# A change to a kernel

A Trainium2 kernel in raw Bass. Each change is traced through the code before it is run; then its result is given, and at the end why.

## The inputs

From the reference program:

~~~python
kernel_name = 'mk_gnn_resnorm_d1_gnn_r8_cd21a1'
_drawn_inputs = setup_inputs
def setup_inputs(seed: int=0):
    np.random.seed(seed)
    _w = jnp.asarray
    def _rec_inputs():
        import jax
        import jax.numpy as jnp
        _gk = jax.random.key(seed)
        x = -0.000202 + 1 * jax.random.normal(jax.random.fold_in(_gk, 1), (6250, 128), jnp.float32)
        _s = jax.random.randint(jax.random.fold_in(_gk, 2), (100000,), 0, 6250, jnp.int32)
        _d = jax.random.randint(jax.random.fold_in(_gk, 3), (100000,), 0, 6250, jnp.int32)
        _loop = jnp.arange(6250, dtype=jnp.int32)
        src = jnp.concatenate([_s, _d, _loop])
        dst = jnp.concatenate([_d, _s, _loop])
        _o = jnp.argsort(dst, stable=True)
        src = src[_o]
        dst = dst[_o]
        edge_attr_128 = 2.93046e-05 + 1.00006 * jax.random.normal(jax.random.fold_in(_gk, 11), (206250, 128), jnp.float32)
        return (x, src, dst, edge_attr_128)
    x, src, dst, edge_attr_128 = _rec_inputs()
    def _L0_gnn_setup():
        import jax, jax.numpy as jnp
        import numpy as np
        N_NODES = 6250
        N_EDGES = 80000
        D_NODE = 128
        D_EDGE = 128
        IN_NF = D_NODE + D_EDGE
        H_NF = 256
        OUT_NF = 128
        key = jax.random.key(seed)
        k1, k2, k3, k4, k5, k6, k7 = jax.random.split(key, 7)
        node_feats = jax.random.normal(k1, (N_NODES, D_NODE), dtype=jnp.float32)
        edge_index = jax.random.randint(k2, (2, N_EDGES), 0, N_NODES, dtype=jnp.int64)
        edge_attr = jax.random.normal(k3, (N_EDGES, D_EDGE), dtype=jnp.float32)
        s1 = 1.0 / np.sqrt(IN_NF)
        s2 = 1.0 / np.sqrt(H_NF)
        W1 = jax.random.uniform(k4, (IN_NF, H_NF), jnp.float32, -s1, s1)
        b1 = jax.random.uniform(k5, (H_NF,), jnp.float32, -s1, s1)
        W2 = jax.random.uniform(k6, (H_NF, OUT_NF), jnp.float32, -s2, s2)
        b2 = jax.random.uniform(k7, (OUT_NF,), jnp.float32, -s2, s2)
        return {'node_feats': node_feats, 'edge_index': edge_index, 'edge_attr': edge_attr, 'W1': W1, 'b1': b1, 'W2': W2, 'b2': b2}
    _L0_gnn_all = _L0_gnn_setup()
    _L0_gnn_in = {k: v for k, v in _L0_gnn_all.items() if k in ('W1', 'b1', 'W2', 'b2')}
    del _L0_gnn_all
    return {'x': x, 'src': src, 'dst': dst, 'edge_attr_128': edge_attr_128, 'L0_gnn_W1': _L0_gnn_in['W1'], 'L0_gnn_b1': _L0_gnn_in['b1'], 'L0_gnn_W2': _L0_gnn_in['W2'], 'L0_gnn_b2': _L0_gnn_in['b2']}
def setup_inputs(seed=0):
    import zlib
    import numpy as np
    out = dict(_drawn_inputs(seed))
    spreads = {}
    factors = {'L0_gnn_b1': 4.203}
    for name, (base, spread) in spreads.items():
        noise = np.random.default_rng([zlib.crc32(name.encode()), seed]).standard_normal(out[name].shape)
        drawn = base * np.exp(spread * noise) if base else spread * noise
        out[name] = jnp.asarray(drawn.astype(out[name].dtype))
    for name, factor in factors.items():
        out[name] = (out[name] * factor).astype(out[name].dtype)
    return out
~~~

## The kernel

This version passes the check below. Parts that the changes do not touch are left out, as marked.

~~~python
import concourse.bass as bass
from concourse import mybir
from contextlib import ExitStack
def kernel_body(nc, x, src, edge_attr, w1, b1, w2, b2, out):
    f32, i32, bf16 = mybir.dt.float32, mybir.dt.int32, mybir.dt.bfloat16
    ALU = mybir.AluOpType
    ACT = mybir.ActivationFunctionType
    P = 128
    NODES, D = x.shape
    EDGES = edge_attr.shape[0]
    HID = w1.shape[1]
    EPS = 1e-5
    DMA = 16
    GT = 3
    GROUPS = 8
    U = GT * GROUPS
    LOADS = 4
    LT = U // LOADS
    STEPS = EDGES // (P * U)
    COLS = STEPS * U
    REST = EDGES - P * COLS
    RT = -(-REST // P)
    LAST = REST - P * (RT - 1)
    REST_GROUPS = [(0, GT), (GT, RT)]
    E = len(REST_GROUPS)
    assert GT < RT <= 2 * GT and COLS + RT <= (STEPS + 1) * U
    TABLES = 4
    REST_TABLES = [0, 0, 0, 1]
    FIRST_TABLES = [0, 1, 0, 1] + [(2, 0, 1)[u % 3] for u in range(U - 5)] + [3]
    LOOP_TABLES = [u % TABLES for u in range(U)]
    END_TABLES = [u % (TABLES - 1) for u in range(U)]
    ROWS = NODES + P
    SPLIT = 64
    assert ROWS <= SPLIT * 256 and U % (2 * LOADS) == 0 and len(REST_TABLES) == RT
    DW = D + 1
    NT = NODES // P
    NREST = NODES - P * NT
    QT = 4
    SLOTS = 4
    assert NT % (QT * SLOTS) == 0 and NT + 2 < STEPS and STEPS % 8 == 3 and D == P and HID == 2 * P
    TURNS = NT // (QT * SLOTS)
    CHUNKS = NT // QT + 1
    part_loads = DMA * (TABLES - 1)
    def tiles_of(c):
        return 1 if c == 0 else QT
    def tile_of(c):
        return NT if c == 0 else (c - 1) * QT
    before = [(REST_TABLES + FIRST_TABLES).count(r) for r in range(TABLES)]
    in_step = [LOOP_TABLES.count(r) for r in range(TABLES)]
    before_end = [before[r] + (STEPS - 2) * in_step[r] for r in range(TABLES)]
# ... lines 51 to 54 left out
    out_v = out[0:P * NT, :].rearrange("(p n) f -> p n f", p=P)
    tables = [nc.dram_tensor(f"table{r}", (ROWS, D), f32, kind="Internal").ap() for r in range(TABLES)]
    tables_v = [t[0:P * NT, :].rearrange("(p n) f -> p n f", p=P) for t in tables]
    ZW = ROWS // 6
    assert ROWS % 6 == 0 and (ROWS * D) // P == ROWS
    with ExitStack() as ctx:
        ctx.enter_context(nc.allow_non_contiguous_dma(reason="b1 as a column, src pieces"))
        def sb(name, shape, dt):
            return ctx.enter_context(nc.sbuf_tensor(name, shape, dt))
        def pb(name):
            return ctx.enter_context(nc.psum_tensor(name, [P, 512], f32))
        def sem(name):
            return ctx.enter_context(nc.semaphore(name))
# ... lines 68 to 86 left out
        zeros = sb("zeros", [P, ZW], f32)
# ... lines 88 to 93 left out
        bias = sb("bias", [1, D], f32)
# ... lines 95 to 98 left out
        y0 = sb("y0", [P, NT + 1, D], f32)
        early = sb("early", [P, NT + 1, D], f32)
        part = [sb(f"part{r}", [P, SLOTS, QT, D], f32) for r in range(TABLES - 1)]
        agg_t = sb("agg_t", [P, 2, QT * P], f32)
        z = sb("z", [P, 2, QT, D], f32)
        stats = sb("stats", [P, QT, 6], f32)
        mv = sb("mv", [P, 2, QT, 2], f32)
        std = sb("std", [P, 2, QT], f32)
        rstd = sb("rstd", [P, 2, QT], f32)
        shift = sb("shift", [P, 2, QT], f32)
        eps = sb("eps", [P, 1], f32)
        p_src = [pb("p_src0"), pb("p_src1")]
        p_sum = [pb("p_sum0"), pb("p_sum1")]
# ... lines 112 to 116 left out
        src_loaded = sem("src_loaded")
        rest_loaded = sem("rest_loaded")
        weights_loaded = sem("weights_loaded")
        x_rest_loaded = sem("x_rest_loaded")
        x_loaded = sem("x_loaded")
        data_loaded = [sem(f"data_loaded{q}") for q in range(LOADS)]
        table_zeroed = [sem(f"table_zeroed{r}") for r in range(TABLES)]
        zeros_ready = sem("zeros_ready")
        fills_ready = sem("fills_ready")
        consts_ready = sem("consts_ready")
# ... lines 127 to 150 left out
        y0_ready = sem("y0_ready")
        part_loaded = [sem(f"part_loaded{s}") for s in range(SLOTS)]
        early_loaded = sem("early_loaded")
        half_added = sem("half_added")
        agg_ready = sem("agg_ready")
        agg_t_done = sem("agg_t_done")
        agg_t_ready = sem("agg_t_ready")
        map_done = sem("map_done")
        z_ready = sem("z_ready")
        stats_ready = sem("stats_ready")
        rstd_ready = sem("rstd_ready")
        quarter_added = sem("quarter_added")
        moments_ready = sem("moments_ready")
        std_ready = sem("std_ready")
        scale_ready = sem("scale_ready")
        result_ready = sem("result_ready")
        stored = sem("stored")
        block = ctx.enter_context(nc.Block())
        @block.sync
        def _(sp):
            sp.dma_start(src_i[:, U:U + COLS], src_v).then_inc(src_loaded, DMA)
            sp.wait_ge(pool_fills, 1)
            sp.dma_start(src_i[:, 0:RT - 1],
                         src[P * COLS:EDGES - LAST].rearrange("(p c) -> p c", p=P)).then_inc(rest_loaded, DMA)
            sp.dma_start(src_i[0:LAST, RT - 1:RT],
                         src[EDGES - LAST:EDGES].rearrange("(p c) -> p c", p=LAST)).then_inc(rest_loaded, DMA)
            sp.wait_ge(fills_ready, 1)
            sp.dma_start(data_rest[:, 0:RT - 1, 0:D],
                         edge_attr[P * COLS:EDGES - LAST, :].rearrange("(p c) f -> p c f", p=P)
                         ).then_inc(data_rest_loaded, DMA)
            sp.dma_start(data_rest[0:LAST, RT - 1, 0:D],
                         edge_attr[EDGES - LAST:EDGES, :]).then_inc(data_rest_loaded, DMA)
            for q in range(LOADS):
                sp.dma_start(data[:, q * LT:(q + 1) * LT, 0:D],
                             edges_v[:, q * LT:(q + 1) * LT, :]).then_inc(data_loaded[q], DMA)
            sp.dma_start(w1_sb[:, :, :], w1.rearrange("(k p) h -> p k h", p=P)).then_inc(weights_loaded, DMA)
            sp.dma_start(w2_sb[:, :, :], w2.rearrange("(k p) h -> p k h", p=P)).then_inc(weights_loaded, DMA)
            sp.dma_start(b1_sb[:, :], b1.rearrange("(k p) -> p k", p=P)).then_inc(weights_loaded, DMA)
            sp.dma_start(b2_sb[:, :], b2.rearrange("(o f) -> o f", o=1)).then_inc(weights_loaded, DMA)
            sp.dma_start(x_rest[0:NREST, :], x[P * NT:NODES, :]).then_inc(x_rest_loaded, DMA)
            sp.dma_start(x_tile[:, :], x_v[:, 0, :]).then_inc(x_loaded, DMA)
            def load_edges(step):
                for q in range(LOADS):
                    sp.wait_ge(summed, step * GROUPS + (E + (q + 1) * GROUPS // LOADS))
                    sp.dma_start(data[:, q * LT:(q + 1) * LT, 0:D],
                                 edges_v[:, bass.ds(step * U + (U + q * LT), LT), :]
                                 ).then_inc(data_loaded[q], DMA)
# ... lines 198 to 206 left out
            sp.wait_ge(landed[out_of_use], DMA * table_total[out_of_use])
            sp.dma_start(early[:, NT, :], tables[out_of_use][P * NT:P * NT + P, :]).then_inc(early_loaded, DMA)
            for q in range(NT // QT):
                sp.wait_ge(landed[0], DMA * (before_end[0] + q // 2))
                sp.dma_start(early[:, q * QT:(q + 1) * QT, :], tables_v[out_of_use][:, q * QT:(q + 1) * QT, :]
                             ).then_inc(early_loaded, DMA)
            for r in range(TABLES - 1):
                sp.wait_ge(landed[r], DMA * table_total[r])
            for r in range(TABLES - 1):
                sp.dma_start(part[r][:, 0, 0, :], tables[r][P * NT:P * NT + P, :]).then_inc(part_loaded[0], DMA)
            def load_chunk(c, s):
                for r in range(TABLES - 1):
                    sp.dma_start(part[r][:, s, :, :], tables_v[r][:, bass.ds((c - 1) * QT, QT), :]
                                 ).then_inc(part_loaded[s], DMA)
            def store_chunk(c):
                sp.wait_ge(result_ready, c + 1)
                sp.dma_start(out_v[:, bass.ds((c - 1) * QT, QT), :], y0[:, bass.ds((c - 1) * QT, QT), :]
                             ).then_inc(stored, DMA)
            for c in range(1, SLOTS):
                load_chunk(c, c)
            sp.wait_ge(agg_t_done, 1)
            load_chunk(SLOTS, 0)
            sp.wait_ge(result_ready, 1)
            sp.dma_start(out[P * NT:NODES, :], y0[0:NREST, NT, :]).then_inc(stored, DMA)
            with sp.Fori(1, TURNS) as turn:
                for s in range(SLOTS):
                    c = turn * SLOTS + (s + 1)
                    sp.wait_ge(agg_t_done, c - (SLOTS - 1))
                    load_chunk(c, (s + 1) % SLOTS)
                    store_chunk(c - SLOTS)
            for c in range(CHUNKS - SLOTS, CHUNKS):
                store_chunk(c)
            sp.wait_ge(stored, DMA * CHUNKS)
        @block.gpsimd
        def _(pool):
            nc.gpsimd.iota(src_i[:, RT - 1:U], [[0, U - RT + 1]], base=NODES, channel_multiplier=1
                           ).then_inc(pool_fills, 1)
            nc.gpsimd.memset(ident_b[:, :], 0.0)
            nc.gpsimd.memset(pick_1[:, :], 0.0)
            nc.gpsimd.memset(ident[:, :], 0.0).then_inc(pool_step, 1)
            pool.wait_ge(pool_step, 1)
            nc.gpsimd.affine_select(out=pick_1[:, :], in_=pick_1[:, :], compare_op=ALU.not_equal, fill=1.0,
                                    base=0, pattern=[[-1, U]], channel_multiplier=1).then_inc(pool_step, 1)
            pool.wait_ge(pool_step, 2)
            nc.gpsimd.affine_select(out=pick_1[:, :], in_=pick_1[:, :], compare_op=ALU.not_equal, fill=1.0,
                                    base=-U, pattern=[[-1, U]], channel_multiplier=1).then_inc(pool_step, 1)
            nc.gpsimd.affine_select(out=ident_b[:, :], in_=ident_b[:, :], compare_op=ALU.not_equal, fill=1.0,
                                    base=0, pattern=[[-1, P]], channel_multiplier=1)
            nc.gpsimd.iota(spare_i[:, :], [[0, 1]], base=NODES, channel_multiplier=1)
            nc.gpsimd.iota(weight_i[:, :], [[0, 1]], base=(127 + 60) << 23, channel_multiplier=-(1 << 23))
            nc.gpsimd.iota(limit_i[:, :], [[0, 1]], base=((127 + 61) << 23) + (1 << 21),
                           channel_multiplier=-(1 << 23)).then_inc(consts_ready, 1)
            nc.gpsimd.affine_select(out=ident[:, :], in_=ident[:, :], compare_op=ALU.not_equal, fill=1.0,
                                    base=0, pattern=[[-1, P]], channel_multiplier=1).then_inc(ident_ready, 1)
            def scatter(slot, r, done, group_count):
                pool.wait_ge(table_zeroed[r], DMA)
                if group_count is not None:
                    pool.wait_ge(index_ready, group_count)
                if not (isinstance(done, int) and done == 0):
                    pool.wait_ge(landed[r], done)
                pool.indirect_dma_start(
                    out=tables[r][:, :], out_offset=bass.IndirectOffsetOnAxis(ap=index[:, slot:slot + 1], axis=0),
                    in_=sums[:, slot // GT, slot % GT, 0:D], in_offset=None,
                    compute_op=ALU.add).then_inc(landed[r], DMA)
            for t, r in enumerate(REST_TABLES):
                scatter(U + t, r, DMA * REST_TABLES[:t].count(r), t // GT + 1 if t % GT == 0 else None)
            for u, r in enumerate(FIRST_TABLES):
                scatter(u, r, DMA * (REST_TABLES + FIRST_TABLES[:u]).count(r),
                        E + u // GT + 1 if u % GT == 0 else None)
            landed_count = [pool.alloc_register(f"landed_count{r}") for r in range(TABLES)]
            index_count = pool.alloc_register("index_count")
            for r in range(TABLES):
                pool.reg_mov(landed_count[r], DMA * (before[r] - 1))
            pool.reg_mov(index_count, E + GROUPS)
            assert all(n > 0 for n in before)
            with pool.Fori(1, STEPS - 1) as step:
                for u, r in enumerate(LOOP_TABLES):
                    pool.reg_add(landed_count[r], landed_count[r], DMA)
                    if u % GT == 0:
                        pool.reg_add(index_count, index_count, 1)
                    scatter(u, r, landed_count[r], index_count if u % GT == 0 else None)
            for u, r in enumerate(END_TABLES):
                scatter(u, r, DMA * (before_end[r] + END_TABLES[:u].count(r)),
                        E + (STEPS - 1) * GROUPS + u // GT + 1 if u % GT == 0 else None)
            def add_half(s, n, loads):
                pool.wait_ge(part_loaded[s], loads)
                nc.gpsimd.tensor_tensor(out=part[1][:, s, 0:n, :], in0=part[1][:, s, 0:n, :],
                                        in1=part[2][:, s, 0:n, :], op=ALU.add).then_inc(half_added, 1)
            for c in range(SLOTS):
                add_half(c, tiles_of(c), part_loads)
            with pool.Fori(1, TURNS) as turn:
                for s in range(SLOTS):
                    add_half(s, QT, turn * part_loads + part_loads)
            add_half(0, QT, part_loads * (TURNS + 1))
        @block.scalar
        def _(act):
            act.wait_ge(zeros_ready, 1)
            act.wait_ge(src_loaded, DMA)
            for r in range(TABLES):
                act.dma_start(tables[r].rearrange("a f -> (a f)").rearrange("(p b c) -> p b c", p=P, b=6),
                              zeros[:, :].unsqueeze(1).to_broadcast([P, 6, ZW])).then_inc(table_zeroed[r], DMA)
            act.wait_ge(pool_step, 3)
            nc.scalar.copy(pick[:, :, :], pick_1[:, :].unsqueeze(2).to_broadcast([2 * U, U, P])).then_inc(pick_ready, 1)
            def copy_prep(first, i, count):
                act.wait_ge(prep_done, count)
                nc.scalar.copy(hilo_t[:, bass.ds(first, 4), :],
                               p_prep[i][0:2 * U, :].rearrange("p (b c) -> p b c", c=P)).then_inc(prep_copied, 1)
            copy_prep(0, 0, 1)
            def take_sums(slot, bank, tiles, count):
                act.wait_ge(summed, count)
                nc.scalar.copy(sums[:, slot, 0:tiles, :], p_sum[bank][:, 0:tiles * DW].rearrange(
                    "p (t c) -> p t c", c=DW)).then_inc(sums_ready, 1)
# ... lines 319 to 322 left out
            with act.Fori(0, STEPS // 8) as turn:
                for i in range(2):
                    copy_prep(turn * 8 + (4 + 4 * i), 1 - i, turn * 2 + (i + 2))
            act.wait_ge(w1_t_done, 1)
            nc.scalar.copy(w1_t[:, :, :], p_xt[:, :].rearrange("p (b c) -> p b c", c=P)).then_inc(w1_t_ready, 1)
            act.wait_ge(wab_done, 1)
            nc.scalar.copy(wab[:, :, :], p_y[:, 0:2 * D].rearrange("p (b c) -> p b c", c=D))
            nc.scalar.copy(bias[:, :], p_y[0:1, 2 * D:3 * D]).then_inc(wab_ready, 1)
            def copy_x_t(n):
                act.wait_ge(x_t_done, n + 1)
                act.wait_ge(y_done, n)
                nc.scalar.copy(x_t[:, :], p_xt[:, 0:P]).then_inc(x_t_ready, 1)
            copy_x_t(0)
            def steps(step, slot_landed, node):
                for k in range(GROUPS):
                    for u in range(k * GT, (k + 1) * GT):
                        act.wait_ge(*slot_landed(u))
                    take_sums(k, k % 2, GT, step * GROUPS + (E + k + 1))
                    if node and k == 1:
                        copy_x_t(step)
            def after_first(u):
                r = FIRST_TABLES[u]
                return landed[r], DMA * (REST_TABLES + FIRST_TABLES[:u + 1]).count(r)
            def after(step):
                def slot_landed(u):
                    r = LOOP_TABLES[u]
                    return landed[r], (step - 2) * (DMA * in_step[r]) + DMA * (
                        before[r] + LOOP_TABLES[:u + 1].count(r))
                return slot_landed
# ... lines 352 to 356 left out
            steps(STEPS - 1, after(STEPS - 1), False)
            def copy_agg_t(s, n, count):
                act.wait_ge(agg_t_done, count + 1)
                if not (isinstance(count, int) and count < 2):
                    act.wait_ge(map_done, count - 1)
                nc.scalar.copy(agg_t[:, s % 2, 0:n * P], p_prep[s % 2][:, 0:n * P]).then_inc(agg_t_ready, 1)
            def root(s, n, count):
                act.wait_ge(moments_ready, count + 1)
                nc.scalar.activation(std[:, s % 2, 0:n], mv[:, s % 2, 0:n, 1], ACT.Sqrt, bias=eps[:, :]
                                     ).then_inc(std_ready, 1)
            def normalise(c, s, n, tile):
                act.wait_ge(scale_ready, c + 1)
                for t in range(n):
                    last = nc.scalar.activation(y0[:, bass.ds(tile + t, 1), :].rearrange("p n f -> p (n f)"),
                                                z[:, s % 2, t, :], ACT.Identity,
                                                bias=shift[:, s % 2, t:t + 1], scale=rstd[:, s % 2, t:t + 1])
                last.then_inc(result_ready, 1)
            for c in range(SLOTS):
                copy_agg_t(c, tiles_of(c), c)
                if c >= 1:
                    root(c - 1, tiles_of(c - 1), c - 1)
                if c >= 2:
                    normalise(c - 2, c - 2, tiles_of(c - 2), tile_of(c - 2))
            with act.Fori(1, TURNS) as turn:
                for s in range(SLOTS):
                    c = turn * SLOTS + s
                    copy_agg_t(s, QT, c)
                    root((s - 1) % SLOTS, QT, c - 1)
                    normalise(c - 2, (s - 2) % SLOTS, QT, (c - 3) * QT)
            copy_agg_t(0, QT, CHUNKS - 1)
            root(SLOTS - 1, QT, CHUNKS - 2)
            normalise(CHUNKS - 3, SLOTS - 2, QT, tile_of(CHUNKS - 3))
            root(0, QT, CHUNKS - 1)
            normalise(CHUNKS - 2, SLOTS - 1, QT, tile_of(CHUNKS - 2))
            normalise(CHUNKS - 1, 0, QT, tile_of(CHUNKS - 1))
        @block.vector
        def _(dve):
            nc.vector.memset(zeros[:, :], 0.0).then_inc(zeros_ready, 1)
            nc.vector.memset(data_rest[:, RT - 1, :], 0.0)
            nc.vector.memset(x_rest[:, :], 0.0).then_inc(fills_ready, 1)
            nc.vector.memset(ones[:, :], 1.0)
            nc.vector.memset(eps[:, :], EPS)
            dve.wait_ge(src_loaded, DMA)
            dve.wait_ge(rest_loaded, 2 * DMA)
            for i, (b0, b1_) in enumerate(((0, 4), (4, STEPS + 1))):
                c0, c1 = b0 * U, b1_ * U
                hi = src_hi[:, c0:c1]
                nc.vector.tensor_scalar(hi, src_i[:, c0:c1], -SPLIT, None, ALU.bitwise_and).then_inc(dve_step, 1)
                nc.vector.tensor_copy(src_f[:, c0:c1], src_i[:, c0:c1])
                dve.wait_ge(dve_step, i + 1)
                hi = hi.rearrange("p (b w) -> p b w", w=U)
                nc.vector.tensor_copy(hilo[:, b0:b1_, 0, :], hi)
                nc.vector.tensor_tensor(hilo[:, b0:b1_, 1, :], src_i[:, c0:c1].rearrange("p (b w) -> p b w", w=U),
                                        hi, ALU.subtract).then_inc(hilo_ready, 1)
                if i == 0:
                    dve.wait_ge(consts_ready, 1)
                    nc.vector.tensor_copy(spare_f[:, :], spare_i[:, :])
                    nc.vector.tensor_copy(data_rest[:, :, D:DW], weight.unsqueeze(1).to_broadcast([P, RT, 1]))
                    nc.vector.tensor_copy(data[:, :, D:DW], weight.unsqueeze(1).to_broadcast([P, U, 1])
                                          ).then_inc(weights_ready, 1)
            dve.wait_ge(weights_ready, 1)
            dve.wait_ge(hilo_ready, 2)
            def compare(k, tiles, col, group):
                dve.wait_ge(src_spread, group + 1)
                if not (isinstance(group, int) and group < 2):
                    dve.wait_ge(summed, group - 1)
                nc.vector.tensor_tensor(
                    same[:, k % 2, 0:tiles, :], p_src[k % 2][:, 0:tiles * P].rearrange("p (t c) -> p t c", c=P),
                    src_f[:, bass.ds(col, tiles)].unsqueeze(2).to_broadcast([P, tiles, P]), ALU.is_equal
                ).then_inc(same_ready, 1)
            def rows(k, tiles, col, group):
                dve.wait_ge(sums_ready, group + 1)
                nc.vector.tensor_scalar(flag[:, k % 2, 0:tiles], sums[:, k, 0:tiles, D], limit, spare_f[:, :],
                                        ALU.is_gt, ALU.mult).then_inc(flag_ready, 1)
                dve.wait_ge(flag_ready, group + 1)
                nc.vector.tensor_tensor(index[:, k * GT:k * GT + tiles], flag[:, k % 2, 0:tiles],
                                        src_f[:, bass.ds(col, tiles)], ALU.max).then_inc(index_ready, 1)
            def add_y0(n, tile, x_used):
                dve.wait_ge(y_done, n + 1)
                nc.vector.tensor_tensor(y0[:, bass.ds(tile, 1), :].rearrange("p n f -> p (n f)"),
                                        p_y[:, 0:D], x_used[:, :], ALU.add).then_inc(y0_ready, 1)
            for e, (t0, t1) in enumerate(REST_GROUPS):
                compare(GROUPS + e, t1 - t0, t0, e)
# ... lines 440 to 442 left out
            def steps(step, node):
                for k in range(GROUPS):
                    compare(k, GT, step * U + (U + k * GT), step * GROUPS + (E + k))
                    if k:
                        rows(k - 1, GT, step * U + (U + (k - 1) * GT), step * GROUPS + (E + k - 1))
                    if node and k == 5:
                        add_y0(step, step - 1, x_tile)
                rows(GROUPS - 1, GT, step * U + (U + (GROUPS - 1) * GT), step * GROUPS + (E + GROUPS - 1))
# ... lines 451 to 453 left out
                steps(step, True)
            with dve.Fori(NT + 1, STEPS) as step:
                steps(step, False)
            dve.wait_ge(early_loaded, DMA * (NT // QT + 1))
            def add_parts(c, s, n, loads, tile):
                dve.wait_ge(part_loaded[s], loads)
                nc.vector.tensor_tensor(part[0][:, s, 0:n, :], part[0][:, s, 0:n, :], early[:, bass.ds(tile, n), :],
                                        ALU.add).then_inc(quarter_added, 1)
                dve.wait_ge(quarter_added, c + 1)
                dve.wait_ge(half_added, c + 1)
                nc.vector.tensor_tensor(part[0][:, s, 0:n, :], part[0][:, s, 0:n, :], part[1][:, s, 0:n, :],
                                        ALU.add).then_inc(agg_ready, 1)
            def moments(c, s, n, tile):
                dve.wait_ge(map_done, c + 1)
                if not (isinstance(c, int) and c < 2):
                    dve.wait_ge(result_ready, c - 1)
                nc.vector.tensor_tensor(z[:, s % 2, 0:n, :], p_src[s % 2][:, 0:n * D].rearrange(
                    "p (t c) -> p t c", c=D), y0[:, bass.ds(tile, n), :], ALU.add).then_inc(z_ready, 1)
                dve.wait_ge(z_ready, c + 1)
                for t in range(n):
                    last = nc.vector.bn_stats(stats[:, t, :], z[:, s % 2, t, :])
                last.then_inc(stats_ready, 1)
            def aggregate(c, s, n):
                for t in range(n):
                    last = nc.vector.bn_aggr(mv[:, s % 2, t, :], stats[:, t, :])
                last.then_inc(moments_ready, 1)
            def scales(c, s, n):
                dve.wait_ge(std_ready, c + 1)
                dve.wait_ge(stats_ready, min(c + 2, CHUNKS) if isinstance(c, int) else c + 2)
                nc.vector.reciprocal(rstd[:, s % 2, 0:n], std[:, s % 2, 0:n]).then_inc(rstd_ready, 1)
                if not (isinstance(c, int) and c + 1 == CHUNKS):
                    aggregate(c + 1, (s + 1) % SLOTS, tiles_of(c + 1) if isinstance(c, int) else QT)
                dve.wait_ge(rstd_ready, c + 1)
                nc.vector.scalar_tensor_tensor(shift[:, s % 2, 0:n], mv[:, s % 2, 0:n, 0], -1.0, rstd[:, s % 2, 0:n],
                                               ALU.mult, ALU.mult).then_inc(scale_ready, 1)
            for c in range(SLOTS):
                add_parts(c, c, tiles_of(c), part_loads, tile_of(c))
                if c >= 1:
                    moments(c - 1, c - 1, tiles_of(c - 1), tile_of(c - 1))
                if c == 1:
                    dve.wait_ge(stats_ready, 1)
                    aggregate(0, 0, tiles_of(0))
                if c >= 2:
                    scales(c - 2, c - 2, tiles_of(c - 2))
            with dve.Fori(1, TURNS) as turn:
                for s in range(SLOTS):
                    c = turn * SLOTS + s
                    add_parts(c, s, QT, turn * part_loads + part_loads, (c - 1) * QT)
                    moments(c - 1, (s - 1) % SLOTS, QT, (c - 2) * QT)
                    scales(c - 2, (s - 2) % SLOTS, QT)
            add_parts(CHUNKS - 1, 0, QT, part_loads * (TURNS + 1), tile_of(CHUNKS - 1))
            moments(CHUNKS - 2, SLOTS - 1, QT, tile_of(CHUNKS - 2))
            scales(CHUNKS - 3, SLOTS - 2, QT)
            moments(CHUNKS - 1, 0, QT, tile_of(CHUNKS - 1))
            scales(CHUNKS - 2, SLOTS - 1, QT)
            scales(CHUNKS - 1, 0, QT)
        @block.tensor
        def _(pe):
            pe.wait_ge(consts_ready, 1)
            pe.wait_ge(hilo_ready, 1)
            def prepare(first, i):
                for b in range(4):
                    last = nc.tensor.matmul(
                        p_prep[i][0:2 * U, b * P:(b + 1) * P],
                        lhsT=hilo[:, bass.ds(first + b, 1), :, :].rearrange("p b h u -> p (b h u)"),
                        rhs=ident_b[:, :], start=True, stop=True)
                last.then_inc(prep_done, 1)
            prepare(0, 0)
            def turn_x(n, x_used):
                nc.tensor.transpose(p_xt[:, 0:P], x_used[:, :], ident[:, :]).then_inc(x_t_done, 1)
            def map_x(n):
                pe.wait_ge(x_t_ready, n + 1)
                pe.wait_ge(y0_ready, n)
                nc.tensor.matmul(p_y[:, 0:D], lhsT=x_t[:, :], rhs=wab[:, 0, :], start=True, stop=False)
                nc.tensor.matmul(p_y[:, 0:D], lhsT=ones[:, :], rhs=bias[:, :], start=False, stop=True
                                 ).then_inc(y_done, 1)
            pe.wait_ge(prep_copied, 1)
            pe.wait_ge(pick_ready, 1)
            def spread(k, tiles, block_at):
                for t in range(tiles):
                    last = nc.tensor.matmul(
                        p_src[k % 2][:, t * P:(t + 1) * P],
                        lhsT=pick[:, k * GT + t, :],
                        rhs=hilo_t[:, bass.ds(block_at, 1), :].rearrange("q b j -> q (b j)"), start=True, stop=True)
                last.then_inc(src_spread, 1)
            def add_up(k, tiles, rows_of, group):
                pe.wait_ge(same_ready, group + 1)
                if not (isinstance(group, int) and group < 2):
                    pe.wait_ge(sums_ready, group - 1)
                for t in range(tiles):
                    last = nc.tensor.matmul(p_sum[k % 2][:, t * DW:(t + 1) * DW], lhsT=same[:, k % 2, t, :],
                                            rhs=rows_of[:, t, :], start=True, stop=True)
                last.then_inc(summed, 1)
# ... lines 547 to 555 left out
            def steps(step, node):
                for k in range(GROUPS):
                    group = step * GROUPS + (E + k)
                    if k == 0:
                        spread(0, GT, step + 1)
                    if k + 1 < GROUPS:
                        spread(k + 1, GT, step + 1)
                    if k % (GROUPS // LOADS) == 0:
                        pe.wait_ge(data_loaded[k // (GROUPS // LOADS)], step * DMA + DMA)
                    add_up(k, GT, data[:, k * GT:(k + 1) * GT, :], group)
                    if node and k == 0:
                        pe.wait_ge(x_loaded, step * DMA)
                        turn_x(step, x_tile)
                    if node and k == 3:
                        map_x(step)
# ... lines 571 to 602 left out
            pe.wait_ge(same_ready, STEPS * GROUPS + E)
            def map_chunk(c, s, n):
                pe.wait_ge(agg_ready, c + 1)
                if not (isinstance(c, int) and c < 2):
                    pe.wait_ge(agg_t_ready, c - 1)
                for t in range(n):
                    last = nc.tensor.transpose(p_prep[s % 2][:, t * P:(t + 1) * P], part[0][:, s, t, :], ident[:, :])
                last.then_inc(agg_t_done, 1)
                pe.wait_ge(agg_t_ready, c + 1)
                if not (isinstance(c, int) and c < 2):
                    pe.wait_ge(z_ready, c - 1)
                for t in range(n):
                    last = nc.tensor.matmul(p_src[s % 2][:, t * D:(t + 1) * D],
                                            lhsT=agg_t[:, s % 2, t * P:(t + 1) * P], rhs=wab[:, 1, :],
                                            start=True, stop=True)
                last.then_inc(map_done, 1)
            for c in range(SLOTS):
                map_chunk(c, c, tiles_of(c))
            with pe.Fori(1, TURNS) as turn:
                for s in range(SLOTS):
                    map_chunk(turn * SLOTS + s, s, QT)
            map_chunk(CHUNKS - 1, 0, QT)
_INS = ['x', 'src', 'edge_attr_128', 'L0_gnn_W1', 'L0_gnn_b1', 'L0_gnn_W2', 'L0_gnn_b2']
def kernel(**inputs):
    import numpy as _np
    import concourse.bacc as _bacc
    from concourse import mybir as _mybir
    from concourse.bass_utils import run_bass_kernel_spmd as _run
    nc = _bacc.Bacc("TRN2", target_bir_lowering=False, num_devices=1)
    arrays, args = {}, []
    for name in _INS:
        a = _np.ascontiguousarray(inputs[name])
        arrays[f"in_{name}_dram"] = a
        args.append(nc.dram_tensor(f"in_{name}_dram", a.shape, _mybir.dt.from_np(a.dtype), kind="ExternalInput").ap())
    args.append(nc.dram_tensor("out_0_dram", inputs["x"].shape, _mybir.dt.float32, kind="ExternalOutput").ap())
    kernel_body(nc, *args)
    r = _run(nc, [arrays], core_ids=[0])
    return r.results[0]["out_0_dram"]
~~~

## The check

Each version is built for the chip and then run in the instruction-level simulator with its race detector on. The run must end, and the outputs must be finite and agree with the reference within bounds. A version can fail by a data race, a semaphore race, a deadlock, NaN or inf, wrong values, a read of memory that it has not written, or a refusal by the build. The simulator fills memory that was never written with NaN and refuses most reads of bytes that still belong to an earlier tile.

## Change 1, to the kernel above

~~~diff
--- before.py
+++ after.py
@@ -42,9 +42,7 @@
     CHUNKS = NT // QT + 1
     part_loads = DMA * (TABLES - 1)
     def tiles_of(c):
-        return 1 if c == 0 else QT
-    def tile_of(c):
-        return NT if c == 0 else (c - 1) * QT
+        return 1 if c == CHUNKS - 1 else QT
     before = [(REST_TABLES + FIRST_TABLES).count(r) for r in range(TABLES)]
     in_step = [LOOP_TABLES.count(r) for r in range(TABLES)]
     before_end = [before[r] + (STEPS - 2) * in_step[r] for r in range(TABLES)]
@@ -55,8 +53,9 @@
     out_v = out[0:P * NT, :].rearrange("(p n) f -> p n f", p=P)
     tables = [nc.dram_tensor(f"table{r}", (ROWS, D), f32, kind="Internal").ap() for r in range(TABLES)]
     tables_v = [t[0:P * NT, :].rearrange("(p n) f -> p n f", p=P) for t in tables]
-    ZW = ROWS // 6
-    assert ROWS % 6 == 0 and (ROWS * D) // P == ROWS
+    ZP = 6
+    ZW = ROWS // ZP
+    assert ROWS % ZP == 0 and (ROWS * D) // P == ROWS
     with ExitStack() as ctx:
         ctx.enter_context(nc.allow_non_contiguous_dma(reason="b1 as a column, src pieces"))
         def sb(name, shape, dt):
@@ -100,12 +99,12 @@
         early = sb("early", [P, NT + 1, D], f32)
         part = [sb(f"part{r}", [P, SLOTS, QT, D], f32) for r in range(TABLES - 1)]
         agg_t = sb("agg_t", [P, 2, QT * P], f32)
-        z = sb("z", [P, 2, QT, D], f32)
+        z = sb("z", [P, SLOTS, QT, D], f32)
         stats = sb("stats", [P, QT, 6], f32)
-        mv = sb("mv", [P, 2, QT, 2], f32)
-        std = sb("std", [P, 2, QT], f32)
-        rstd = sb("rstd", [P, 2, QT], f32)
-        shift = sb("shift", [P, 2, QT], f32)
+        mv = sb("mv", [P, SLOTS, QT, 2], f32)
+        std = sb("std", [P, SLOTS, QT], f32)
+        rstd = sb("rstd", [P, SLOTS, QT], f32)
+        shift = sb("shift", [P, SLOTS, QT], f32)
         eps = sb("eps", [P, 1], f32)
         p_src = [pb("p_src0"), pb("p_src1")]
         p_sum = [pb("p_sum0"), pb("p_sum1")]
@@ -151,6 +150,7 @@
         y0_ready = sem("y0_ready")
         part_loaded = [sem(f"part_loaded{s}") for s in range(SLOTS)]
         early_loaded = sem("early_loaded")
+        two_added = sem("two_added")
         half_added = sem("half_added")
         agg_ready = sem("agg_ready")
         agg_t_done = sem("agg_t_done")
@@ -159,7 +159,6 @@
         z_ready = sem("z_ready")
         stats_ready = sem("stats_ready")
         rstd_ready = sem("rstd_ready")
-        quarter_added = sem("quarter_added")
         moments_ready = sem("moments_ready")
         std_ready = sem("std_ready")
         scale_ready = sem("scale_ready")
@@ -180,15 +179,31 @@
                          ).then_inc(data_rest_loaded, DMA)
             sp.dma_start(data_rest[0:LAST, RT - 1, 0:D],
                          edge_attr[EDGES - LAST:EDGES, :]).then_inc(data_rest_loaded, DMA)
-            for q in range(LOADS):
+            sp.wait_ge(zeros_ready, 1)
+            def zero(r, piece):
+                if piece >= 2:
+                    sp.wait_ge(table_zeroed[r], DMA * (piece - 1))
+                sp.dma_start(tables[r].rearrange("a f -> (a f)").rearrange("(p b c) -> p b c", p=P, b=ZP)[:, piece, :],
+                             zeros[:, :]).then_inc(table_zeroed[r], DMA)
+            def first_load(q):
                 sp.dma_start(data[:, q * LT:(q + 1) * LT, 0:D],
                              edges_v[:, q * LT:(q + 1) * LT, :]).then_inc(data_loaded[q], DMA)
+            for piece in range(ZP):
+                zero(0, piece)
+            first_load(0)
+            for piece in range(ZP):
+                zero(1, piece)
+                if piece % 2 and piece // 2 + 1 < LOADS:
+                    first_load(piece // 2 + 1)
             sp.dma_start(w1_sb[:, :, :], w1.rearrange("(k p) h -> p k h", p=P)).then_inc(weights_loaded, DMA)
             sp.dma_start(w2_sb[:, :, :], w2.rearrange("(k p) h -> p k h", p=P)).then_inc(weights_loaded, DMA)
             sp.dma_start(b1_sb[:, :], b1.rearrange("(k p) -> p k", p=P)).then_inc(weights_loaded, DMA)
             sp.dma_start(b2_sb[:, :], b2.rearrange("(o f) -> o f", o=1)).then_inc(weights_loaded, DMA)
             sp.dma_start(x_rest[0:NREST, :], x[P * NT:NODES, :]).then_inc(x_rest_loaded, DMA)
             sp.dma_start(x_tile[:, :], x_v[:, 0, :]).then_inc(x_loaded, DMA)
+            for r in range(2, TABLES):
+                for piece in range(ZP):
+                    zero(r, piece)
             def load_edges(step):
                 for q in range(LOADS):
                     sp.wait_ge(summed, step * GROUPS + (E + (q + 1) * GROUPS // LOADS))
@@ -212,30 +227,29 @@
                              ).then_inc(early_loaded, DMA)
             for r in range(TABLES - 1):
                 sp.wait_ge(landed[r], DMA * table_total[r])
-            for r in range(TABLES - 1):
-                sp.dma_start(part[r][:, 0, 0, :], tables[r][P * NT:P * NT + P, :]).then_inc(part_loaded[0], DMA)
             def load_chunk(c, s):
                 for r in range(TABLES - 1):
-                    sp.dma_start(part[r][:, s, :, :], tables_v[r][:, bass.ds((c - 1) * QT, QT), :]
+                    sp.dma_start(part[r][:, s, :, :], tables_v[r][:, bass.ds(c * QT, QT), :]
                                  ).then_inc(part_loaded[s], DMA)
             def store_chunk(c):
                 sp.wait_ge(result_ready, c + 1)
-                sp.dma_start(out_v[:, bass.ds((c - 1) * QT, QT), :], y0[:, bass.ds((c - 1) * QT, QT), :]
+                sp.dma_start(out_v[:, bass.ds(c * QT, QT), :], y0[:, bass.ds(c * QT, QT), :]
                              ).then_inc(stored, DMA)
-            for c in range(1, SLOTS):
+            for c in range(SLOTS):
                 load_chunk(c, c)
-            sp.wait_ge(agg_t_done, 1)
-            load_chunk(SLOTS, 0)
-            sp.wait_ge(result_ready, 1)
-            sp.dma_start(out[P * NT:NODES, :], y0[0:NREST, NT, :]).then_inc(stored, DMA)
             with sp.Fori(1, TURNS) as turn:
                 for s in range(SLOTS):
-                    c = turn * SLOTS + (s + 1)
+                    c = turn * SLOTS + s
                     sp.wait_ge(agg_t_done, c - (SLOTS - 1))
-                    load_chunk(c, (s + 1) % SLOTS)
+                    load_chunk(c, s)
                     store_chunk(c - SLOTS)
-            for c in range(CHUNKS - SLOTS, CHUNKS):
+            sp.wait_ge(agg_t_done, CHUNKS - SLOTS)
+            for r in range(TABLES - 1):
+                sp.dma_start(part[r][:, 0, 0, :], tables[r][P * NT:P * NT + P, :]).then_inc(part_loaded[0], DMA)
+            for c in range(CHUNKS - 1 - SLOTS, CHUNKS - 1):
                 store_chunk(c)
+            sp.wait_ge(result_ready, CHUNKS)
+            sp.dma_start(out[P * NT:NODES, :], y0[0:NREST, NT, :]).then_inc(stored, DMA)
             sp.wait_ge(stored, DMA * CHUNKS)
         @block.gpsimd
         def _(pool):
@@ -259,7 +273,7 @@
             nc.gpsimd.affine_select(out=ident[:, :], in_=ident[:, :], compare_op=ALU.not_equal, fill=1.0,
                                     base=0, pattern=[[-1, P]], channel_multiplier=1).then_inc(ident_ready, 1)
             def scatter(slot, r, done, group_count):
-                pool.wait_ge(table_zeroed[r], DMA)
+                pool.wait_ge(table_zeroed[r], DMA * ZP)
                 if group_count is not None:
                     pool.wait_ge(index_ready, group_count)
                 if not (isinstance(done, int) and done == 0):
@@ -288,23 +302,19 @@
             for u, r in enumerate(END_TABLES):
                 scatter(u, r, DMA * (before_end[r] + END_TABLES[:u].count(r)),
                         E + (STEPS - 1) * GROUPS + u // GT + 1 if u % GT == 0 else None)
-            def add_half(s, n, loads):
-                pool.wait_ge(part_loaded[s], loads)
+            pool.wait_ge(early_loaded, DMA * CHUNKS)
+            for c in range(CHUNKS):
+                s, n = c % SLOTS, tiles_of(c)
+                pool.wait_ge(part_loaded[s], part_loads * (c // SLOTS + 1))
                 nc.gpsimd.tensor_tensor(out=part[1][:, s, 0:n, :], in0=part[1][:, s, 0:n, :],
-                                        in1=part[2][:, s, 0:n, :], op=ALU.add).then_inc(half_added, 1)
-            for c in range(SLOTS):
-                add_half(c, tiles_of(c), part_loads)
-            with pool.Fori(1, TURNS) as turn:
-                for s in range(SLOTS):
-                    add_half(s, QT, turn * part_loads + part_loads)
-            add_half(0, QT, part_loads * (TURNS + 1))
+                                        in1=part[2][:, s, 0:n, :], op=ALU.add).then_inc(two_added, 1)
+                pool.wait_ge(two_added, c + 1)
+                nc.gpsimd.tensor_tensor(out=part[1][:, s, 0:n, :], in0=part[1][:, s, 0:n, :],
+                                        in1=early[:, c * QT:c * QT + n, :], op=ALU.add).then_inc(half_added, 1)
         @block.scalar
         def _(act):
-            act.wait_ge(zeros_ready, 1)
-            act.wait_ge(src_loaded, DMA)
-            for r in range(TABLES):
-                act.dma_start(tables[r].rearrange("a f -> (a f)").rearrange("(p b c) -> p b c", p=P, b=6),
-                              zeros[:, :].unsqueeze(1).to_broadcast([P, 6, ZW])).then_inc(table_zeroed[r], DMA)
+            act.wait_ge(fills_ready, 2)
+            nc.scalar.activation(std[:, 0, 0:1], eps[:, :], ACT.Sqrt)
             act.wait_ge(pool_step, 3)
             nc.scalar.copy(pick[:, :, :], pick_1[:, :].unsqueeze(2).to_broadcast([2 * U, U, P])).then_inc(pick_ready, 1)
             def copy_prep(first, i, count):
@@ -362,40 +372,40 @@
                 nc.scalar.copy(agg_t[:, s % 2, 0:n * P], p_prep[s % 2][:, 0:n * P]).then_inc(agg_t_ready, 1)
             def root(s, n, count):
                 act.wait_ge(moments_ready, count + 1)
-                nc.scalar.activation(std[:, s % 2, 0:n], mv[:, s % 2, 0:n, 1], ACT.Sqrt, bias=eps[:, :]
+                nc.scalar.activation(std[:, s, 0:n], mv[:, s, 0:n, 1], ACT.Sqrt, bias=eps[:, :]
                                      ).then_inc(std_ready, 1)
             def normalise(c, s, n, tile):
                 act.wait_ge(scale_ready, c + 1)
                 for t in range(n):
                     last = nc.scalar.activation(y0[:, bass.ds(tile + t, 1), :].rearrange("p n f -> p (n f)"),
-                                                z[:, s % 2, t, :], ACT.Identity,
-                                                bias=shift[:, s % 2, t:t + 1], scale=rstd[:, s % 2, t:t + 1])
+                                                z[:, s, t, :], ACT.Identity,
+                                                bias=shift[:, s, t:t + 1], scale=rstd[:, s, t:t + 1])
                 last.then_inc(result_ready, 1)
             for c in range(SLOTS):
                 copy_agg_t(c, tiles_of(c), c)
                 if c >= 1:
                     root(c - 1, tiles_of(c - 1), c - 1)
                 if c >= 2:
-                    normalise(c - 2, c - 2, tiles_of(c - 2), tile_of(c - 2))
+                    normalise(c - 2, c - 2, tiles_of(c - 2), (c - 2) * QT)
             with act.Fori(1, TURNS) as turn:
                 for s in range(SLOTS):
                     c = turn * SLOTS + s
                     copy_agg_t(s, QT, c)
                     root((s - 1) % SLOTS, QT, c - 1)
-                    normalise(c - 2, (s - 2) % SLOTS, QT, (c - 3) * QT)
-            copy_agg_t(0, QT, CHUNKS - 1)
+                    normalise(c - 2, (s - 2) % SLOTS, QT, (c - 2) * QT)
+            copy_agg_t(0, 1, CHUNKS - 1)
             root(SLOTS - 1, QT, CHUNKS - 2)
-            normalise(CHUNKS - 3, SLOTS - 2, QT, tile_of(CHUNKS - 3))
-            root(0, QT, CHUNKS - 1)
-            normalise(CHUNKS - 2, SLOTS - 1, QT, tile_of(CHUNKS - 2))
-            normalise(CHUNKS - 1, 0, QT, tile_of(CHUNKS - 1))
+            normalise(CHUNKS - 3, SLOTS - 2, QT, NT - 2 * QT)
+            root(0, 1, CHUNKS - 1)
+            normalise(CHUNKS - 2, SLOTS - 1, QT, NT - QT)
+            normalise(CHUNKS - 1, 0, 1, NT)
         @block.vector
         def _(dve):
             nc.vector.memset(zeros[:, :], 0.0).then_inc(zeros_ready, 1)
             nc.vector.memset(data_rest[:, RT - 1, :], 0.0)
             nc.vector.memset(x_rest[:, :], 0.0).then_inc(fills_ready, 1)
             nc.vector.memset(ones[:, :], 1.0)
-            nc.vector.memset(eps[:, :], EPS)
+            nc.vector.memset(eps[:, :], EPS).then_inc(fills_ready, 1)
             dve.wait_ge(src_loaded, DMA)
             dve.wait_ge(rest_loaded, 2 * DMA)
             for i, (b0, b1_) in enumerate(((0, 4), (4, STEPS + 1))):
@@ -454,42 +464,38 @@
                 steps(step, True)
             with dve.Fori(NT + 1, STEPS) as step:
                 steps(step, False)
-            dve.wait_ge(early_loaded, DMA * (NT // QT + 1))
-            def add_parts(c, s, n, loads, tile):
+            def add_parts(c, s, n, loads):
                 dve.wait_ge(part_loaded[s], loads)
-                nc.vector.tensor_tensor(part[0][:, s, 0:n, :], part[0][:, s, 0:n, :], early[:, bass.ds(tile, n), :],
-                                        ALU.add).then_inc(quarter_added, 1)
-                dve.wait_ge(quarter_added, c + 1)
                 dve.wait_ge(half_added, c + 1)
                 nc.vector.tensor_tensor(part[0][:, s, 0:n, :], part[0][:, s, 0:n, :], part[1][:, s, 0:n, :],
                                         ALU.add).then_inc(agg_ready, 1)
             def moments(c, s, n, tile):
                 dve.wait_ge(map_done, c + 1)
-                if not (isinstance(c, int) and c < 2):
-                    dve.wait_ge(result_ready, c - 1)
-                nc.vector.tensor_tensor(z[:, s % 2, 0:n, :], p_src[s % 2][:, 0:n * D].rearrange(
+                if not (isinstance(c, int) and c < SLOTS):
+                    dve.wait_ge(result_ready, c - (SLOTS - 1))
+                nc.vector.tensor_tensor(z[:, s, 0:n, :], p_src[s % 2][:, 0:n * D].rearrange(
                     "p (t c) -> p t c", c=D), y0[:, bass.ds(tile, n), :], ALU.add).then_inc(z_ready, 1)
                 dve.wait_ge(z_ready, c + 1)
                 for t in range(n):
-                    last = nc.vector.bn_stats(stats[:, t, :], z[:, s % 2, t, :])
+                    last = nc.vector.bn_stats(stats[:, t, :], z[:, s, t, :])
                 last.then_inc(stats_ready, 1)
             def aggregate(c, s, n):
                 for t in range(n):
-                    last = nc.vector.bn_aggr(mv[:, s % 2, t, :], stats[:, t, :])
+                    last = nc.vector.bn_aggr(mv[:, s, t, :], stats[:, t, :])
                 last.then_inc(moments_ready, 1)
             def scales(c, s, n):
                 dve.wait_ge(std_ready, c + 1)
                 dve.wait_ge(stats_ready, min(c + 2, CHUNKS) if isinstance(c, int) else c + 2)
-                nc.vector.reciprocal(rstd[:, s % 2, 0:n], std[:, s % 2, 0:n]).then_inc(rstd_ready, 1)
+                nc.vector.reciprocal(rstd[:, s, 0:n], std[:, s, 0:n]).then_inc(rstd_ready, 1)
                 if not (isinstance(c, int) and c + 1 == CHUNKS):
                     aggregate(c + 1, (s + 1) % SLOTS, tiles_of(c + 1) if isinstance(c, int) else QT)
                 dve.wait_ge(rstd_ready, c + 1)
-                nc.vector.scalar_tensor_tensor(shift[:, s % 2, 0:n], mv[:, s % 2, 0:n, 0], -1.0, rstd[:, s % 2, 0:n],
+                nc.vector.scalar_tensor_tensor(shift[:, s, 0:n], mv[:, s, 0:n, 0], -1.0, rstd[:, s, 0:n],
                                                ALU.mult, ALU.mult).then_inc(scale_ready, 1)
             for c in range(SLOTS):
-                add_parts(c, c, tiles_of(c), part_loads, tile_of(c))
+                add_parts(c, c, tiles_of(c), part_loads)
                 if c >= 1:
-                    moments(c - 1, c - 1, tiles_of(c - 1), tile_of(c - 1))
+                    moments(c - 1, c - 1, tiles_of(c - 1), (c - 1) * QT)
                 if c == 1:
                     dve.wait_ge(stats_ready, 1)
                     aggregate(0, 0, tiles_of(0))
@@ -498,15 +504,15 @@
             with dve.Fori(1, TURNS) as turn:
                 for s in range(SLOTS):
                     c = turn * SLOTS + s
-                    add_parts(c, s, QT, turn * part_loads + part_loads, (c - 1) * QT)
-                    moments(c - 1, (s - 1) % SLOTS, QT, (c - 2) * QT)
+                    add_parts(c, s, QT, turn * part_loads + part_loads)
+                    moments(c - 1, (s - 1) % SLOTS, QT, (c - 1) * QT)
                     scales(c - 2, (s - 2) % SLOTS, QT)
-            add_parts(CHUNKS - 1, 0, QT, part_loads * (TURNS + 1), tile_of(CHUNKS - 1))
-            moments(CHUNKS - 2, SLOTS - 1, QT, tile_of(CHUNKS - 2))
+            add_parts(CHUNKS - 1, 0, 1, part_loads * (TURNS + 1))
+            moments(CHUNKS - 2, SLOTS - 1, QT, NT - QT)
             scales(CHUNKS - 3, SLOTS - 2, QT)
-            moments(CHUNKS - 1, 0, QT, tile_of(CHUNKS - 1))
+            moments(CHUNKS - 1, 0, 1, NT)
             scales(CHUNKS - 2, SLOTS - 1, QT)
-            scales(CHUNKS - 1, 0, QT)
+            scales(CHUNKS - 1, 0, 1)
         @block.tensor
         def _(pe):
             pe.wait_ge(consts_ready, 1)
@@ -621,7 +627,7 @@
             with pe.Fori(1, TURNS) as turn:
                 for s in range(SLOTS):
                     map_chunk(turn * SLOTS + s, s, QT)
-            map_chunk(CHUNKS - 1, 0, QT)
+            map_chunk(CHUNKS - 1, 0, 1)
 _INS = ['x', 'src', 'edge_attr_128', 'L0_gnn_W1', 'L0_gnn_b1', 'L0_gnn_W2', 'L0_gnn_b2']
 def kernel(**inputs):
     import numpy as _np
~~~

### Trace

1. Hunks, in order.
   - `tiles_of` gives 1 for `CHUNKS - 1` instead of chunk 0, and `tile_of` goes.
   - `ZP = 6` names the zeroing pieces.
   - `z`, `mv`, `std`, `rstd` and `shift` go from 2 slots to `SLOTS`.
   - Semaphore `two_added` comes, `quarter_added` goes.
   - SP zeroes the tables in 24 DMAs on `table_zeroed[r]`, mixed with the first loads.
   - SP chunk loads and stores use tile `c * QT`; the remainder chunk moves to the end.
   - GpSimd waits for `DMA * ZP`, then adds part 2 and `early` into `part[1]`.
   - ScalarE loses the zeroing DMAs, gains a warm-up Sqrt, and indexes by `s`.
   - VectorE increments `fills_ready` twice, drops the `early` add, and changes its `result_ready` wait.
   - TensorE's last chunk has one tile.

2. Constants. NODES 6250 gives NT = 48 and NREST = 106. CHUNKS = 13, TURNS = 3, ROWS = 6378, ZW = 1063. Chunks 0..11 now cover tiles 0..47 and chunk 12 covers tile 48. SBUF growth is 4096 bytes for `z` and 160 for the small tiles; the total cannot be formed with the declarations left out. Lines using `tile_of` in left-out parts cannot be seen.

3. Zeroing addresses. A table is 816384 fp32, 6378 per partition row, split as 6 × 1063. `[:, piece, :]` is [128, 1063], the shape of `zeros`. Six pieces cover the table. `sp.wait_ge(zeros_ready, 1)` precedes them, and the memset of `zeros` carries that increment. Shapes and source data are sound.

4. Does the scatter see a fully zeroed table? `pool.wait_ge(table_zeroed[r], DMA * ZP)` asks for 96, and six DMAs give exactly 96. Only the full total meets it, so the scatters are ordered after all pieces.

5. What do the waits inside `zero` mean? `sp.wait_ge(table_zeroed[r], DMA * (piece - 1))` for table 0:
   - pieces 0 and 1 are issued without a wait, so 32 increments may be outstanding;
   - piece 2 waits for 16, which piece 0, piece 1 or a mixture can supply;
   - piece 3 waits for 32 with pieces 0, 1 and 2 issued (48 possible);
   - piece 5 waits for 64 with 80 possible.
   
   Could the SP queue order the pieces? The Trainium skill's DMA page says completion is not FIFO per issuing engine, and that two DMAs in flight on one semaphore let a wait pass on the later one's early engine completions. It advises one semaphore per slot in flight. So the wait for 16 does not mean piece 0 has landed; different increments can meet it. No other line orders piece 0 before piece 1: no wait stands between them. This does not close.

6. Do the bytes suffer? The pieces write disjoint ranges and only read `zeros`, so the wait is a throttle and no data depends on it. The values stay right. The wait itself remains one that different increments can meet, which is a semaphore race under the check.

7. Do the printed older waits show the same shape? `landed[r]` has at most one scatter outstanding, because each scatter waits for the full earlier count. `rest_loaded` is awaited at its total of 32. `early_loaded` is awaited at 13 × 16, its total. `part_loaded[s]` is separate per slot and is awaited at whole groups of 48. The partial total in step 5 is new among the printed lines.

8. Deadlock at the start? SP's pieces wait only on their own DMAs. `zeros_ready` and `fills_ready` come from VectorE memsets before VectorE's wait on `src_loaded`. Tables 2 and 3 are zeroed before the `load_edges` loop, and no SP wait among them needs a scatter. It progresses.

9. `fills_ready` now gets two increments, both from VectorE in order. SP's wait at 1 is met by the `x_rest` memset, ScalarE's wait at 2 by the `eps` memset. The warm-up Sqrt reads `eps` after that and writes `std[:, 0, 0:1]`; the next writer is `root(0, ...)` on the same strict-FIFO queue, after many waits. Its output is never read before `root` overwrites it.

10. GpSimd adds. For c = 0 it waits for `early_loaded` 208 and `part_loaded[0]` 48. The first add raises `two_added` to 1 and the wait for 1 precedes the second add, which reads `part[1]` and `early[:, 0:4]`. For c = 12, slot 0 waits for 192 and reads `early[:, 48:49]`, loaded from the remainder rows. All operands are SBUF. Its END scatters are all issued before the `early_loaded` wait, so SP's waits on `landed` can be met.

11. Part reuse. Chunk 4 loads slot 0 after `agg_t_done` 1, chunk 11 loads slot 3 after 8, and the remainder loads slot 0 after 9, which is chunk 8's transpose. Each transpose follows `agg_ready`, after VectorE and, through `half_added`, GpSimd are done. Group counts per slot 0 are 48, 96, 144 and 192, matching `part_loads * (TURNS + 1)`.

12. Four-slot buffers. `moments(c)` waits for `result_ready` c - 3, meaning `normalise(c - 4)` finished; for c = 4 that is 1, for c = 12 it is 9. The first loop trip's `moments(3)` waits for 0 harmlessly. `rstd` and `shift` are written in `scales(c)`, after `moments(c)` on the same engine, so that wait covers them too. ScalarE read `mv` of c - 4 before `std_ready` c - 3, already awaited; VectorE's own read of it in `scales(c - 4)` came before `result_ready` c - 3, awaited in `moments(c)`.

13. Tail. `scales(10)` aggregates chunk 11 with four tiles; `scales(11)` aggregates chunk 12 with one; `scales(12)` aggregates none. Their `stats_ready` waits are 12, 13 and 13, after `moments(11)` and `moments(12)`. Normalise tiles are 40, 44 and 48. Stores are 8 + 4 + 1 = 13, matching `DMA * CHUNKS`. At c = 11 SP's wait for result 8 needs chunk 9 only, already loaded.

14. Weighing. The chunk renumbering, slot widths and GpSimd additions hold together. The one fault found is the throttle in `zero`: with two DMAs outstanding on `table_zeroed[r]`, the wait for 16 before piece 2 can be met by either. It stands on every schedule, near the start. The forecast is a semaphore race there; the doubt is whether the checker treats DMAs of one queue as ordered, which the skill does not grant.

Verdict before the run: it fails with a semaphore race (chance of passing: 35 in 100).

### Result

The version failed with a semaphore race.

~~~text
SemaphoreRace: SP (I-63) waits for semaphore $109 table_zeroed0 >= 16, which can be met by SP (I-60) (incremented it to 16) and also by SP (I-61) (incremented it to 32): on hardware the wait may pass after either.
~~~

## Trying a fix

Step 5 found this fault: I-63 is piece 2's wait for 16 on `table_zeroed0`, I-60 and I-61 are pieces 0 and 1. Tables 1 to 3 share it. A repair must leave one DMA outstanding per semaphore; splitting by piece parity keeps two in flight.

~~~diff
--- before.py
+++ after.py
@@ -120,5 +120,5 @@
         x_loaded = sem("x_loaded")
         data_loaded = [sem(f"data_loaded{q}") for q in range(LOADS)]
-        table_zeroed = [sem(f"table_zeroed{r}") for r in range(TABLES)]
+        table_zeroed = [[sem(f"table_zeroed{r}_{i}") for i in range(2)] for r in range(TABLES)]
         zeros_ready = sem("zeros_ready")
         fills_ready = sem("fills_ready")
@@ -183,7 +183,7 @@
             def zero(r, piece):
                 if piece >= 2:
-                    sp.wait_ge(table_zeroed[r], DMA * (piece - 1))
+                    sp.wait_ge(table_zeroed[r][piece % 2], DMA * (piece // 2))
                 sp.dma_start(tables[r].rearrange("a f -> (a f)").rearrange("(p b c) -> p b c", p=P, b=ZP)[:, piece, :],
-                             zeros[:, :]).then_inc(table_zeroed[r], DMA)
+                             zeros[:, :]).then_inc(table_zeroed[r][piece % 2], DMA)
             def first_load(q):
                 sp.dma_start(data[:, q * LT:(q + 1) * LT, 0:D],
@@ -274,5 +274,6 @@
                                     base=0, pattern=[[-1, P]], channel_multiplier=1).then_inc(ident_ready, 1)
             def scatter(slot, r, done, group_count):
-                pool.wait_ge(table_zeroed[r], DMA * ZP)
+                for i in range(2):
+                    pool.wait_ge(table_zeroed[r][i], DMA * (ZP // 2))
                 if group_count is not None:
                     pool.wait_ge(index_ready, group_count)
~~~

Pieces 2 and 3 wait for 16 and pieces 4 and 5 for 32, each on its own parity, where every issued increment is counted and the next follows the wait. Both parities end at 48, so a scatter still sees all six pieces. The patch adds four semaphores; a left-out use of `table_zeroed` would break but is unlikely. A later fault may have been hidden, though steps 7 to 13 recount cleanly. Chance of passing: 85 in 100.

The patched version passed the check.

The run confirms that one semaphore for each parity ends the race, and that no second fault stood behind it. The patched version was not run on a chip. The patch cures the fault, keeps two pieces in flight and gives up no part of the change; it costs four semaphores. "A repair must leave one DMA outstanding per semaphore" is too strong: `rest_loaded` has two, awaited at their total of 32.

## Why change 1 failed

The deciding rule is that a wait must not be one that different increments can meet. Where equal DMA increments share a semaphore, as here, one that the wait did not count is safe only when ordered after the wait or after the counted ones; piece 1 has neither: it is issued before the wait for 16, and its place behind piece 0 in one queue does not order its increments after piece 0's, since the Trainium skill's DMA page says that completion is not FIFO per issuing engine. In the passing kernel each table had one zeroing DMA on its semaphore and a wait for its full 16.

On a chip the values would stand. The pieces write disjoint ranges from an unchanging `zeros`, the ambiguous waits only throttle, and scatters wait for all 96. Only the checker objects.

The trace in hindsight. Step 5 decided it, and step 6 rightly kept the data out of the fault. The result settles step 14's doubt for this wait: the checker does not treat the increments of these two DMAs of one queue as ordered. Steps 2 and 7 were limited to printed lines, the SBUF total and other waits being partly left out; the patched version's pass shows that neither hid a fault. The trace named no second fault, and none appeared.

To carry over. When one DMA is split into pieces that share a semaphore and a wait throttles them, compare each wait with the increments of all pieces issued before it. A wait below that total can be met by different pieces, even on one queue, unless something such as an earlier wait orders the uncounted increments after the counted ones.
